# A change to a kernel

A Trainium2 kernel in raw Bass. Each change is traced through the code before it is run; then its result is given, and at the end why.

## The inputs

The reference program's inputs, by name, type and shape:

~~~text
L0_attn_x: float32 [4, 4096, 512]
L0_attn_Wq: float32 [512, 512]
L0_attn_bq: float32 [512]
L0_attn_Wk: float32 [512, 512]
L0_attn_bk: float32 [512]
L0_attn_Wv: float32 [512, 512]
L0_attn_bv: float32 [512]
L0_attn_Wo: float32 [512, 512]
L0_attn_bo: float32 [512]
L0_ffn_weight: float32 [512, 512]
L0_ffn_bias: float32 [512]
~~~

## The kernel

This version passes the check below. Parts that the changes do not touch are left out, as marked.

~~~python
from contextlib import ExitStack
import concourse.bass as bass
from concourse import mybir
F32 = mybir.dt.float32
F32R = mybir.dt.float32r
FP8 = mybir.dt.float8e4
ALU = mybir.AluOpType
ACT = mybir.ActivationFunctionType
AX_X = mybir.AxisListType.X
P = 128
NSEQ, LEN, D = 4, 4096, 512
HEADS, DH = 16, 32
G = D // P
HPG = P // DH
TILES = LEN // P
ROWS = NSEQ * P
BLOCK = 32
NBLK = D // BLOCK
# ... lines 19 to 23 left out
SEG = 4 + P
CARRY = 3
# ... lines 26 to 36 stand in the diff
def tile_of(stage):
    name, n = stage
    if name in ("xd", "f") or stage == ("o", 3):
        return -1
    return 1 if name == "x" else 0
def count(tile, n, per=4):
    return tile * per + n + 1
def build(nc, x, wq, wk, wv, wo, wf, bq, bk, bv, bo, bf, consts, out):
    ctx = ExitStack()
    with ctx:
        def sb(name, shape, dt=F32):
            return ctx.enter_context(nc.sbuf_tensor(name, shape, dt))
        def ps(name, shape):
            return ctx.enter_context(nc.psum_tensor(name, shape, F32))
        def sem(name):
            return ctx.enter_context(nc.semaphore(name))
        w_hi = {m: sb(f"w{m}_hi", [P, G, D], F32R) for m in "qkvof"}
# ... lines 54 to 59 stand in the diff
        bias_o = sb("bias_o", [P, D])
        bias_f = sb("bias_f", [P, D])
        ident = sb("ident", [P, P])
        causal = sb("causal", [P, P])
        den_sel = sb("den_sel", [P, G, DH])
# ... lines 65 to 67 left out
        in_seq = sb("in_seq", [P, NSEQ, SEG])
        x_in = sb("x_in", [P, NSEQ, D])
# ... lines 70 to 72 left out
        exp_t = sb("exp_t", [P, 2, ROWS])
        KT = sb("KT", [P, G, NSEQ, SEG])
        QT = sb("QT", [P, G, ROWS])
        V = sb("V", [P, NSEQ, D])
        kc = sb("kc", [P, G, NSEQ, SEG])
        den = sb("den", [P, P])
        rinv = sb("rinv", [P, P])
        rinv_hi = sb("rinv_hi", [P, P], F32R)
# ... lines 81 to 87 stand in the diff
        o_buf = sb("o_buf", [P, 2, D])
        q8 = sb("q8", [P, NSEQ, D], FP8)
        amax = sb("amax", [P, NSEQ, NBLK])
        xs = sb("xs", [P, NSEQ, NBLK])
        rxs = sb("rxs", [P, NSEQ, NBLK])
        xd = sb("xd", [P, D])
# ... lines 94 to 108 left out
        state_bank = ps("state_bank", [P, NSEQ, G, DH])
        score_bank = [ps(f"score{j}", [P, G, P]) for j in range(HPG)]
# ... lines 111 to 115 left out
        x_in_loaded = [sem(f"x_in_loaded{n}") for n in range(NSEQ)]
        x_res_loaded = [sem(f"x_res_loaded{n}") for n in range(NSEQ)]
# ... lines 118 to 121 left out
        w_lo_set = sem("w_lo_set")
        wf_quantised = sem("wf_quantised")
        wf_tr = sem("wf_tr")
        wf_hi_set = sem("wf_hi_set")
        wf_lo_set = sem("wf_lo_set")
# ... lines 127 to 132 left out
        k_mm = sem("k_mm")
        q_mm = sem("q_mm")
# ... lines 135 to 140 left out
        st_mm = sem("st_mm")
# ... lines 142 to 144 left out
        xT_hi_set = sem("xT_hi_set")
        k_clamped = sem("k_clamped")
# ... lines 147 to 158 stand in the diff
        f_normed = sem("f_normed")
        seen = {n: sem(f"seen_{n}") for n in norms}
# ... lines 161 to 163 left out
        k_set = sem("k_set")
        scanned = sem("scanned")
        kc_set = sem("kc_set")
        q_set = sem("q_set")
# ... lines 168 to 172 left out
        qn_set = sem("qn_set")
# ... lines 174 to 179 left out
        q8_set = sem("q8_set")
# ... lines 181 to 183 left out
        rstd_set = {n: sem(f"rstd_set_{n}") for n in norms}
        kcq_set = [sem("kcq_set_pool"), sem("kcq_set_dve")]
# ... lines 186 to 192 stand in the diff
        N_SMALL = 7
        wf_bank = [work[0], work[1]]
        freed = {"x": (xT_set, 4), "v": (v_set, 4), "kn": (kn_set, 4), "o": (o_biased, 4), "xd": (xdT_set, 4),
                 "f": (f_biased, 4), "att": (oT_set, 4), "den": (den_clamped, 1)}
        def wait_apart(engine, semaphore, value):
            engine.wait_ge(semaphore, value)
            engine.sem_inc(passed, 1)
        def bank(stage):
            return work[BANK_OF[stage]]
        def by_group(flat):
            return flat.rearrange("p (g t) -> p g t", g=G)
        def had_before(stage, here, before):
            at = STAGES.index(stage)
            for back in range(1, at + len(STAGES) + 1):
                turns, other = (at - back) // len(STAGES), STAGES[(at - back) % len(STAGES)]
# ... lines 208 to 213 stand in the diff
            return flat.rearrange("p (b t) -> p b t", b=NSEQ)
        def kcq(ops, g):
            return ops.tensor_tensor(tokens(kc, g), tokens(kc, g), by_seq(QT[:, g, :]), ALU.mult)
        block = ctx.enter_context(nc.Block())
        @block.sync
        def _(sp):
# ... lines 220 to 243 left out
            def load(dst, src, signal):
                sp.dma_start(dst, src).then_inc(signal, 16)
# ... lines 246 to 259 left out
            load(x_res[:, 0, :], consts[:, 3 * P:3 * P + D], small_loaded)
            load(minus_low[:], consts[:, 3 * P + D:3 * P + D + 4], small_loaded)
            for dst, src in ((bias_v, bv), (bias_o, bo), (bias_f, bf)):
                load(dst[:], src.to_broadcast([P, D]), small_loaded)
# ... lines 264 to 267 left out
            turn(TILES, True, False, False)
            for place, s in enumerate(f_place_free):
# ... lines 270 to 282 stand in the diff
                    nc.tensor.matmul(dst, st_hi(c), mv_lo(c), start=False, stop=False)
                    last = nc.tensor.matmul(dst, st_lo(c), mv_hi(c), start=False, stop=(c == G - 1))
                return last
            def by_feature(m, g):
                cols = slice(g * P, (g + 1) * P)
                return product3(score_bank[g][:].rearrange("p g t -> p (g t)"),
# ... lines 289 to 293 left out
            def transposes(stage, src):
                for g in range(G):
                    last = nc.tensor.transpose(bank(stage)[:, g * P:(g + 1) * P], src(g), ident[:])
                return last
            def wf_transposes(g):
                if g < 2:
                    pe.wait_ge(wf_quantised, 4)
                else:
                    pe.wait_ge(wf_lo_set, g - 1)
                for c in range(G):
                    last = nc.tensor.transpose(wf_bank[g % 2][:, c * P:(c + 1) * P], A[:, c, g, :], ident[:])
                last.then_inc(wf_tr, 1)
# ... lines 306 to 308 left out
            def turn(i, here, before):
                prev, cur, nxt = -1 in here, 0 in here, 1 in here
                first = isinstance(i, int) and i == 0
                def k(g):
                    if cur:
                        if g == 0:
                            pe.wait_ge(xT_set, count(i, 3))
                            weights(i, "k")
# ... lines 317 to 333 stand in the diff
                        pe.wait_ge(kcq_set[0], count(i, 1, 2))
                        pe.wait_ge(kcq_set[1], count(i, 1, 2))
                        for g in range(G):
                            for b in range(NSEQ):
                                last = nc.tensor.matmul(bank(("den", 0))[b * DH:(b + 1) * DH, 0:P], den_sel[:, g, :],
                                                        kc[:, g, b, SEG - P:SEG], start=(g == 0), stop=(g == G - 1))
                        last.then_inc(den_mm, 1)
                def spread():
                    if cur:
                        if first:
                            pe.wait_ge(sel_set, 1)
                        pe.wait_ge(rden_set, count(i, 0, 1))
                        for g in range(G):
                            for b in range(NSEQ):
                                rows = slice(b * DH, (b + 1) * DH)
                                last = nc.tensor.matmul(score_bank[b][:, g, :], bc_sel[rows, g, :], rden[rows, :],
                                                        start=True, stop=True)
                                if g == G - 1:
                                    last.then_inc(bc_mm, 1)
# ... lines 353 to 359 stand in the diff
                                rows = slice(j * DH, (j + 1) * DH)
                                last = nc.tensor.matmul(score_bank[j][:, g, :], KT[rows, g, b, SEG - P:SEG],
                                                        QT[rows, g, cols], start=True, stop=True)
                                if g == G - 1:
# ... lines 364 to 398 stand in the diff
                                last = nc.tensor.matmul(state_bank[j * DH:(j + 1) * DH, b, g, :], Kn[:, feats],
                                                        V[:, b, feats], start=False, stop=True,
                                                        skip_group_check=True)
# ... lines 402 to 423 stand in the diff
                if prev:
                    o(i - 1, 3)
# ... lines 426 to 435 left out
                if first:
# ... lines 437 to 440 left out
                if first:
                    wf_transposes(2)
# ... lines 443 to 461 stand in the diff
                attend(1)
# ... lines 463 to 469 stand in the diff
                attend(2)
                state(2)
                kn(3)
# ... lines 473 to 476 left out
                attend(3)
                state(3)
            pe.wait_ge(ident_loaded, 16)
            for b in range(NSEQ):
                found = had_before(("x", b), {1}, set())
                if found:
                    pe.wait_ge(xT_set, count(0, found[0][1]))
# ... lines 484 to 494 left out
        def _(act):
            def high(m):
                act.wait_ge(w_loaded[m], 16)
                nc.scalar.copy(w_hi[m][:], STAGE[m]).then_inc(w_hi_set, 1)
            def wf_high(g):
                act.wait_ge(wf_tr, g + 1)
                nc.scalar.copy(w_hi["f"][:, g, :], wf_bank[g % 2][:]).then_inc(wf_hi_set, 1)
            def selectors():
                act.wait_ge(small_loaded, 16 * N_SMALL)
                nc.scalar.copy(bc_sel[:].rearrange("p g c -> p (g c)"), x_res[:, 0, :]).then_inc(sel_set, 1)
            def x_hi(tile, b):
                act.wait_ge(x_tr, count(tile, b))
                nc.scalar.copy(xT_hi[:, :, b * P:(b + 1) * P], by_group(bank(("x", b))[:])).then_inc(xT_hi_set, 1)
            def norm(tile, n, b, dst, src):
                act.wait_ge(rstd_set[n], count(tile, b))
                return nc.scalar.activation(dst, src, ACT.Identity, bias=shift[n][:, b:b + 1],
                                            scale=rs[n][:, b:b + 1])
            def x_norm(tile, b):
                if b > 0:
                    act.wait_ge(x_tr, count(tile, b - 1))
                elif not (isinstance(tile, int) and tile == 0):
                    act.wait_ge(x_tr, count(tile - 1, 3))
# ... lines 517 to 531 stand in the diff
                def k(g):
                    if cur:
                        if g >= 2:
                            added = (k_set, count(i, g - 2))
                        elif first:
# ... lines 537 to 562 stand in the diff
                    norm(tile, "r", b, o_buf[:, b % 2, :], x_res[:, b, :]).then_inc(r_normed, 1)
                def xd_hi(b):
                    if prev:
                        act.wait_ge(xd_tr, count(i - 1, b))
                        nc.scalar.copy(xdT_hi[b % 2], by_group(bank(("xd", b))[:])).then_inc(xdT_hi_set, 1)
# ... lines 568 to 592 stand in the diff
                xd_hi(2)
# ... lines 594 to 601 stand in the diff
                    wf_high(3)
                    selectors()
                xd_hi(3)
                if nxt:
# ... lines 606 to 642 stand in the diff
                if b == 1:
                    high("k")
# ... lines 645 to 651 left out
        def _(dve):
            def low(m):
                dve.wait_ge(w_hi_set, 1 + W_ORDER.index(m))
                nc.vector.tensor_tensor(w_lo[m][:], STAGE[m], w_hi[m][:].bitcast(F32),
                                        ALU.subtract).then_inc(w_lo_set, 1)
                dve.wait_ge(w_lo_set, 1 + W_ORDER.index(m))
            def wf_low(g):
                dve.wait_ge(wf_hi_set, 1 + g)
                nc.vector.tensor_tensor(w_lo["f"][:, g, :], wf_bank[g % 2][:], w_hi["f"][:, g, :].bitcast(F32),
                                        ALU.subtract).then_inc(wf_lo_set, 1)
            def quantise_wf():
# ... lines 663 to 681 left out
            def stats(tile, n, b, src):
# ... lines 683 to 686 left out
                nc.vector.tensor_scalar(ve[n][:, b:b + 1], mv[n][:, b, 1:2], LN_EPS, None,
                                        ALU.add).then_inc(var_set[n], 1)
# ... lines 689 to 691 left out
            def x_lo(tile, b):
                dve.wait_ge(xT_hi_set, count(tile, b))
                cols = slice(b * P, (b + 1) * P)
                nc.vector.tensor_tensor(xT_lo[:, :, cols], by_group(bank(("x", b))[:]),
# ... lines 696 to 710 stand in the diff
                        if first and g == 0:
                            dve.wait_ge(carry_zeroed, 1)
                            dve.wait_ge(seq_set, 2)
                        nc.vector.tensor_tensor_scan(kc[:, g, :, :].rearrange("p b t -> p (b t)"),
                                                     in_seq[:].rearrange("p b t -> p (b t)"),
                                                     KT[:, g, :, :].rearrange("p b t -> p (b t)"),
                                                     0.0, ALU.mult, ALU.add).then_inc(scanned, 1)
                        dve.wait_ge(scanned, count(i, g))
                        nc.vector.tensor_copy(KT[:, g, :, CARRY], kc[:, g, :, SEG - 1]).then_inc(kc_set, 1)
                def product(g):
                    if cur:
                        dve.wait_ge(q_set, count(i, g))
                        dve.wait_ge(kc_set, count(i, g))
                        kcq(nc.vector, g).then_inc(kcq_set[1], 1)
                def v_bias(b):
                    if cur:
                        dve.wait_ge(v_mm, count(i, b))
                        nc.vector.tensor_tensor(V[:, b, :], bank(("v", b))[:], bias_v[:], ALU.add).then_inc(v_set, 1)
                def invert():
                    if cur:
                        dve.wait_ge(den_mm, count(i, 0, 1))
                        nc.vector.tensor_scalar(den[:], bank(("den", 0))[:, 0:P], DEN_EPS, None,
                                                ALU.max).then_inc(den_clamped, 1)
                        dve.wait_ge(den_clamped, count(i, 0, 1))
                        nc.vector.reciprocal(rinv[:], den[:]).then_inc(den_inverted, 1)
# ... lines 736 to 738 left out
                        nc.vector.scalar_tensor_tensor(rden[:], rinv_hi[:].bitcast(F32), minus_low[:, 0:1], rinv[:],
                                                       ALU.mult, ALU.add).then_inc(rden_set, 1)
                def divide(b):
                    if cur:
                        dve.wait_ge(bc_mm, count(i, b))
                        cols = slice(b * P, (b + 1) * P)
                        nc.vector.tensor_tensor(QT[:, :, cols], score_bank[b][:], QT[:, :, cols],
                                                ALU.mult).then_inc(qn_set, 1)
                def mask(b):
                    if cur:
                        for j in range(HPG):
                            dve.wait_ge(score_mm, count(i, b * HPG + j, 16))
                            nc.vector.tensor_tensor(A[:, j, :, :], score_bank[j][:],
                                                    causal[:].unsqueeze(1).to_broadcast([P, G, P]),
                                                    ALU.mult).then_inc(a_set, 1)
                def o_lo(b):
                    if cur:
                        dve.wait_ge(oT_hi_set, count(i, b))
                        nc.vector.tensor_tensor(oT_lo[:], by_group(bank(("att", b))[:]), oT_hi[:].bitcast(F32),
                                                ALU.subtract).then_inc(oT_set, 1)
                def o_bias(tile, b):
                    dve.wait_ge(o_mm, count(tile, b))
                    nc.vector.tensor_tensor(o_buf[:, b % 2, :], bank(("o", b))[:], bias_o[:],
                                            ALU.add).then_inc(o_biased, 1)
                    dve.wait_ge(o_biased, count(tile, b))
                    stats(tile, "o", b, o_buf[:, b % 2, :])
                def r_stats(tile, b):
                    dve.wait_ge(r_set, count(tile, b))
                    stats(tile, "r", b, x_res[:, b, :])
                def quantise(tile, b):
# ... lines 769 to 779 left out
                    nc.vector.tensor_tensor(q8[:, b, :].rearrange("p (n k) -> p n k", k=BLOCK), zb,
                                            rxs[:, b, :].unsqueeze(2).to_broadcast([P, NBLK, BLOCK]),
                                            ALU.mult, saturate=False).then_inc(q8_set, 1)
                def xd_lo(b):
                    if prev:
                        dve.wait_ge(xdT_hi_set, count(i - 1, b))
                        nc.vector.tensor_tensor(xdT_lo[b % 2], by_group(bank(("xd", b))[:]),
                                                xdT_hi[b % 2].bitcast(F32), ALU.subtract).then_inc(xdT_set, 1)
                def f_bias(b):
                    if prev:
                        dve.wait_ge(f_mm, count(i - 1, b))
                        if b < 3:
                            stores = (i - 1) * F_PLACE.count(F_PLACE[b]) + b // 2
                            dve.wait_ge(f_place_free[F_PLACE[b]], 16 * (1 + stores))
                        nc.vector.tensor_tensor(f_out[b], bank(("f", b))[:], bias_f[:], ALU.add).then_inc(f_biased, 1)
                def f_stats(b):
# ... lines 796 to 804 stand in the diff
                if prev:
# ... lines 806 to 829 stand in the diff
                    x_stats(i + 1, 0)
                phi_q(1)
                f_bias(1)
                f_stats(1)
                xd_lo(2)
                if first:
                    wf_low(0)
                    wf_low(1)
                    low("v")
# ... lines 839 to 842 left out
                if nxt:
# ... lines 844 to 846 left out
                if first:
                    wf_low(2)
                    wf_low(3)
# ... lines 850 to 871 stand in the diff
                    x_lo(i + 1, 1)
                o_lo(1)
# ... lines 874 to 899 stand in the diff
            x_lo(0, 2)
            x_lo(0, 3)
# ... lines 902 to 907 left out
        def _(pool):
            def rstd(tile, n, b):
                pool.wait_ge(var_set[n], count(tile, b))
                nc.gpsimd.tensor_tensor(rs[n][:, b:b + 1], ve[n][:, b:b + 1], minus_half[:],
                                        ALU.pow).then_inc(rs_set[n], 1)
                wait_apart(pool, rs_set[n], count(tile, b))
                nc.gpsimd.tensor_scalar(shift[n][:, b:b + 1], mv[n][:, b, 0:1], rs[n][:, b:b + 1], -1.0,
                                        ALU.mult, ALU.mult).then_inc(rstd_set[n], 1)
            def turn(i, prev, cur, nxt):
                def residual(tile, b):
                    pool.wait_ge(x_res_loaded[b], 16 * count(tile, 0, 1))
                    pool.wait_ge(o_normed, count(tile, b))
                    nc.gpsimd.tensor_tensor(x_res[:, b, :], x_res[:, b, :], o_buf[:, b % 2, :],
                                            ALU.add).then_inc(r_set, 1)
                def dequantise(tile, b):
                    if b > 0:
                        pool.wait_ge(xd_tr, count(tile, b - 1))
                    else:
                        pool.wait_ge(f_place_free[2], 16 * (tile + 1))
                    wait_apart(pool, q8_set, count(tile, b))
                    nc.gpsimd.tensor_tensor(xd[:].rearrange("p (n k) -> p n k", k=BLOCK),
                                            q8[:, b, :].rearrange("p (n k) -> p n k", k=BLOCK),
                                            xs[:, b, :].unsqueeze(2).to_broadcast([P, NBLK, BLOCK]),
                                            ALU.mult).then_inc(xd_set, 1)
                def product(g):
                    if cur:
                        pool.wait_ge(kc_set, count(i, g))
                        pool.wait_ge(q_set, count(i, g))
                        kcq(nc.gpsimd, g).then_inc(kcq_set[0], 1)
                def output(b):
                    if prev:
                        pool.wait_ge(f_normed, count(i - 1, b))
                        nc.gpsimd.tensor_tensor(f_out[b], f_out[b], x_res[:, b, :],
# ... lines 941 to 960 stand in the diff
                output(1)
                if nxt:
                    rstd(i + 1, "x", 2)
# ... lines 964 to 973 stand in the diff
                    residual(i, 0)
                    rstd(i, "r", 0)
# ... lines 976 to 983 stand in the diff
            nc.gpsimd.memset(KT[:, :, :, 0:SEG - P], 0.0).then_inc(carry_zeroed, 1)
            nc.gpsimd.memset(minus_half[:], -0.5)
            nc.gpsimd.memset(rinv[:], 0.0).then_inc(seq_set, 1)
            pool.wait_ge(seq_set, 2)
            for b in range(NSEQ):
                rstd(0, "x", b)
            pool.wait_ge(w_lo_set, 1 + W_ORDER.index("v"))
            nc.gpsimd.memset(S[:], 0.0).then_inc(state_zeroed, 1)
# ... lines 992 to 996 left out
def shape_constants(np):
# ... lines 998 to 1001 left out
    low = np.zeros((P, 4), np.float32)
    for p in range(P):
        for g in range(G):
            for part in (0, HEADS):
                gather[p, g, part + g * HPG + p // DH] = 1.0
        s = p % DH
        spread[p, s % HEADS // HPG, s % HPG * DH:(s % HPG + 1) * DH] = 1.0
        low[p] = -1.0 if s >= HEADS else 0.0
    return np.concatenate([ident, causal, gather.reshape(P, -1), spread.reshape(P, -1), low], axis=1)
def kernel(L0_attn_x, L0_attn_Wq, L0_attn_bq, L0_attn_Wk, L0_attn_bk, L0_attn_Wv, L0_attn_bv,
           L0_attn_Wo, L0_attn_bo, L0_ffn_weight, L0_ffn_bias):
    import numpy as np
    import concourse.bacc as bacc
# ... lines 1015 to 1020 stand in the diff
        return np.ascontiguousarray(np.asarray(v).reshape(G, P).T)
# ... lines 1022 to 1028 stand in the diff
        "consts": shape_constants(np),
    }
    nc = bacc.Bacc("TRN2", target_bir_lowering=False, num_devices=1)
    args = [nc.dram_tensor(f"in_{n}", a.shape, F32, kind="ExternalInput").ap() for n, a in arrays.items()]
    out = nc.dram_tensor("out", (NSEQ, LEN, D), F32, kind="ExternalOutput").ap()
# ... lines 1034 to 1036 left out
~~~

## The check

Each version is built for the chip and then run in the instruction-level simulator with its race detector on. The run must end, and the outputs must be finite and agree with the reference within bounds. A version can fail by a data race, a semaphore race, a deadlock, NaN or inf, wrong values, a read of memory that it has not written, or a refusal by the build. The simulator fills memory that was never written with NaN and refuses most reads of bytes that still belong to an earlier tile.

## Change 1, to the kernel above

~~~diff
--- before.py
+++ after.py
@@ -26,11 +26,11 @@
 W0, W1, W2 = range(3)
 BANK_ORDER = [
     (("o", 3), W0), (("xd", 0), W1), (("f", 0), W2), (("xd", 1), W1), (("f", 1), W0), (("xd", 2), W1),
-    (("f", 2), W2), (("xd", 3), W1), (("den", 0), W0), (("v", 0), W2), (("kn", 0), W1), (("f", 3), W0),
-    (("v", 1), W1), (("x", 0), W2), (("att", 0), W0), (("kn", 1), W2),
-    (("v", 2), W1), (("o", 0), W2), (("x", 1), W0), (("att", 1), W1), (("kn", 2), W0),
-    (("v", 3), W2), (("o", 1), W0), (("x", 2), W1), (("att", 2), W2), (("kn", 3), W1),
-    (("x", 3), W0), (("o", 2), W1), (("att", 3), W0),
+    (("f", 2), W2), (("xd", 3), W1), (("v", 0), W0), (("den", 0), W2), (("kn", 0), W1), (("f", 3), W0),
+    (("v", 1), W1), (("v", 2), W2), (("v", 3), W0), (("x", 0), W1), (("att", 0), W2),
+    (("kn", 1), W0), (("o", 0), W1), (("x", 1), W0), (("att", 1), W2),
+    (("kn", 2), W1), (("o", 1), W0), (("x", 2), W1), (("att", 2), W2),
+    (("kn", 3), W0), (("x", 3), W1), (("o", 2), W0), (("att", 3), W2),
 ]
 BANK_OF = dict(BANK_ORDER)
 STAGES = [stage for stage, _ in BANK_ORDER]
@@ -54,6 +54,8 @@
         w_lo = {m: sb(f"w{m}_lo", [P, G, D], F32R) for m in "qkvof"}
         bias_q = sb("bias_q", [P, G])
         bias_k = sb("bias_k", [P, G])
+        bias_q_plus_1 = sb("bias_q_plus_1", [P, G])
+        bias_k_plus_1 = sb("bias_k_plus_1", [P, G])
         minus_bias_q = sb("minus_bias_q", [P, G])
         minus_bias_k = sb("minus_bias_k", [P, G])
         bias_v = sb("bias_v", [P, D])
@@ -81,7 +83,8 @@
         rden = sb("rden", [P, P], F32R)
         Kn = sb("Kn", [P, D])
         A = sb("A", [P, HPG, G, P])
-        S = sb("S", [P, NSEQ, G, P])
+        S = sb("S", [P, NSEQ, G, DH])
+        past_att = sb("past_att", [P, NSEQ, HPG, P])
         oT_hi = sb("oT_hi", [P, G, P], F32R)
         oT_lo = sb("oT_lo", [P, G, P], F32R)
         x_res = sb("x_res", [P, NSEQ, D])
@@ -147,12 +150,13 @@
         q_clamped = sem("q_clamped")
         k_exp = sem("k_exp")
         q_exp = sem("q_exp")
-        k_act = sem("k_act")
-        q_act = sem("q_act")
         kn_set = sem("kn_set")
         oT_hi_set = sem("oT_hi_set")
         xdT_hi_set = sem("xdT_hi_set")
         s_set = sem("s_set")
+        past_mm = sem("past_mm")
+        past_set = sem("past_set")
+        seeded = sem("seeded")
         xn_set = sem("xn_set")
         o_normed = sem("o_normed")
         r_normed = sem("r_normed")
@@ -186,7 +190,7 @@
         r_set = sem("r_set")
         xd_set = sem("xd_set")
         out_set = sem("out_set")
-        STAGE = {"k": V[:], "q": QT[:], "v": S[:].rearrange("p b g t -> p b (g t)"),
+        STAGE = {"k": V[:], "q": QT[:], "v": past_att[:].rearrange("p b j t -> p b (j t)"),
                  "o": kc[:].rearrange("p g b t -> p (g b t)")[:, 0:G * D].rearrange("p (g d) -> p g d", g=G)}
         W_DRAM = {"k": wk, "q": wq, "v": wv, "o": wo}
         W_ORDER = "kqov"
@@ -208,6 +212,13 @@
                 if BANK_OF[other] == BANK_OF[stage] and tile_of(other) in (before if turns else here):
                     return other, turns
             return None
+        def take(engine, i, stage, here, before):
+            found = had_before(stage, here, before)
+            if found is None:
+                return
+            other, turns = found
+            reader, per = freed[other[0]]
+            engine.wait_ge(reader, count(i + turns + tile_of(other), other[1], per))
         def tokens(t, g):
             return t[:, g, :, SEG - P:SEG]
         def by_seq(flat):
@@ -270,13 +281,6 @@
                 sp.wait_ge(s, 16 * (1 + F_PLACE.count(place) * TILES))
         @block.tensor
         def _(pe):
-            def take(i, stage, here, before):
-                found = had_before(stage, here, before)
-                if found is None:
-                    return
-                other, turns = found
-                reader, per = freed[other[0]]
-                pe.wait_ge(reader, count(i + turns + tile_of(other), other[1], per))
             def product3(dst, st_hi, st_lo, mv_hi, mv_lo):
                 for c in range(G):
                     nc.tensor.matmul(dst, st_hi(c), mv_hi(c), start=(c == 0), stop=False)
@@ -317,17 +321,17 @@
                         by_feature("k", g).then_inc(k_mm, 1)
                 def q(g):
                     if cur:
-                        pe.wait_ge(k_act, count(i, g))
+                        pe.wait_ge(k_set, count(i, g))
                         weights(i, "q")
                         by_feature("q", g).then_inc(q_mm, 1)
                 def v(b):
                     if cur:
-                        take(i, ("v", b), here, before)
+                        take(pe, i, ("v", b), here, before)
                         weights(i, "v")
                         by_row("v", b, xT_hi, xT_lo, slice(b * P, (b + 1) * P)).then_inc(v_mm, 1)
                 def denominators():
                     if cur:
-                        take(i, ("den", 0), here, before)
+                        take(pe, i, ("den", 0), here, before)
                         if first:
                             pe.wait_ge(wf_lo_set, G)
                             pe.wait_ge(small_loaded, 16 * N_SMALL)
@@ -353,7 +357,7 @@
                 def scores(b):
                     if cur:
                         if b == 0:
-                            pe.wait_ge(qn_set, count(i, 3))
+                            pe.wait_ge(past_set, count(i, HPG - 1))
                         cols = slice(b * P, (b + 1) * P)
                         for g in range(G):
                             for j in range(HPG):
@@ -364,35 +368,40 @@
                                     last.then_inc(score_mm, 1)
                 def kn(b):
                     if cur:
-                        take(i, ("kn", b), here, before)
+                        take(pe, i, ("kn", b), here, before)
                         transposes(("kn", b), lambda g: KT[:, g, b, SEG - P:SEG]).then_inc(kn_tr, 1)
-                def attend(b):
-                    if cur:
-                        take(i, ("att", b), here, before)
+                def past_products():
+                    if cur:
                         if first:
                             pe.wait_ge(state_zeroed, 1)
                         else:
-                            pe.wait_ge(s_set, count(i - 1, b))
-                        att = by_group(bank(("att", b))[:])
-                        for g in range(G):
-                            nc.tensor.matmul(att[:, g, :], S[:, b, g, :], QT[:, g, b * P:(b + 1) * P],
-                                             start=(g == 0), stop=False, skip_group_check=True)
+                            pe.wait_ge(s_set, count(i - 1, 0, 1))
+                        wait_apart(pe, qn_set, count(i, 3))
+                        for b in range(NSEQ):
+                            for g in range(G):
+                                for j in range(HPG):
+                                    rows = slice(j * DH, (j + 1) * DH)
+                                    last = nc.tensor.matmul(score_bank[j][g * DH:(g + 1) * DH, b, :], S[rows, b, g, :],
+                                                            QT[rows, g, b * P:(b + 1) * P], start=True, stop=True)
+                        last.then_inc(past_mm, 1)
+                def attend(b):
+                    if cur:
                         pe.wait_ge(a_set, count(i, b * HPG + HPG - 1, 16))
                         pe.wait_ge(v_set, count(i, b))
-                        for g in range(G):
-                            for j in range(HPG):
+                        pe.wait_ge(seeded, count(i, b))
+                        att = by_group(bank(("att", b))[:])
+                        for j in range(HPG):
+                            for g in range(G):
                                 feats = slice((g * HPG + j) * DH, (g * HPG + j + 1) * DH)
-                                last = nc.tensor.matmul(att[j * DH:(j + 1) * DH, g, :], V[:, b, feats],
+                                last = nc.tensor.matmul(att[g * DH:(g + 1) * DH, j, :], V[:, b, feats],
                                                         A[:, j, g, :], start=False, stop=True,
                                                         skip_group_check=True)
                         last.then_inc(att_mm, 1)
                 def state(b):
                     if cur:
                         pe.wait_ge(kn_set, count(i, b))
-                        if b > 0:
-                            pe.wait_ge(s_set, count(i, b - 1))
-                        elif not first:
-                            pe.wait_ge(s_set, count(i - 1, NSEQ - 1))
+                        if b == 0 and not first:
+                            pe.wait_ge(s_set, count(i - 1, 0, 1))
                         for g in range(G):
                             for j in range(HPG):
                                 feats = slice((g * HPG + j) * DH, (g * HPG + j + 1) * DH)
@@ -402,22 +411,22 @@
                         last.then_inc(st_mm, 1)
                 def x_transposes(b):
                     if nxt:
-                        take(i, ("x", b), here, before)
+                        take(pe, i, ("x", b), here, before)
                         pe.wait_ge(xn_set, count(i + 1, b))
                         transposes(("x", b), lambda g: xn[:, g * P:(g + 1) * P]).then_inc(x_tr, 1)
                 def o(tile, b):
-                    take(i, ("o", b), here, before)
+                    take(pe, i, ("o", b), here, before)
                     pe.wait_ge(oT_set, count(tile, b))
                     weights(i, "o")
                     by_row("o", b, oT_hi, oT_lo, slice(0, P)).then_inc(o_mm, 1)
                 def xd_transposes(b):
                     if prev:
-                        take(i, ("xd", b), here, before)
+                        take(pe, i, ("xd", b), here, before)
                         pe.wait_ge(xd_set, count(i - 1, b))
                         transposes(("xd", b), lambda g: xd[:, g * P:(g + 1) * P]).then_inc(xd_tr, 1)
                 def f(b):
                     if prev:
-                        take(i, ("f", b), here, before)
+                        take(pe, i, ("f", b), here, before)
                         pe.wait_ge(xdT_set, count(i - 1, b))
                         by_row("f", b, xdT_hi[b % 2], xdT_lo[b % 2], slice(0, P)).then_inc(f_mm, 1)
                 k(0)
@@ -443,19 +452,21 @@
                     wf_transposes(3)
                 f(2)
                 xd_transposes(3)
+                v(0)
                 denominators()
-                v(0)
                 kn(0)
+                f(3)
                 spread()
-                f(3)
+                v(1)
+                past_products()
+                v(2)
                 scores(0)
-                v(1)
+                v(3)
                 x_transposes(0)
                 attend(0)
                 state(0)
                 kn(1)
                 scores(1)
-                v(2)
                 if cur:
                     o(i, 0)
                 x_transposes(1)
@@ -463,7 +474,6 @@
                 state(1)
                 kn(2)
                 scores(2)
-                v(3)
                 if cur:
                     o(i, 1)
                 x_transposes(2)
@@ -517,15 +527,14 @@
                 norm(tile, "x", b, xn[:], x_in[:, b, :]).then_inc(xn_set, 1)
             def turn(i, prev, cur, nxt):
                 first = isinstance(i, int) and i == 0
-                def feature_map(m, g, dst, mm, added, clamped, exp_done, done):
-                    bias, minus_bias = {"q": (bias_q, minus_bias_q), "k": (bias_k, minus_bias_k)}[m]
+                def clamped_exp(m, g, mm, added, clamped, exp_done):
+                    minus_bias = {"q": minus_bias_q, "k": minus_bias_k}[m]
                     act.wait_ge(mm, count(i, g))
                     if added is not None:
                         act.wait_ge(*added)
                     y = score_bank[g][:].rearrange("p g t -> p (g t)")
                     nc.scalar.activation(exp_t[:, g % 2, :], y, ACT.Relu, bias=minus_bias[:, g:g + 1],
                                          scale=-1.0).then_inc(clamped, 1)
-                    nc.scalar.activation(dst, by_seq(y), ACT.Relu, bias=bias[:, g:g + 1]).then_inc(done, 1)
                     act.wait_ge(clamped, count(i, g))
                     nc.scalar.activation(exp_t[:, g % 2, :], exp_t[:, g % 2, :], ACT.Exp,
                                          scale=-1.0).then_inc(exp_done, 1)
@@ -537,26 +546,38 @@
                             added = None
                         else:
                             added = (q_set, count(i - 1, g + 2))
-                        feature_map("k", g, tokens(KT, g), k_mm, added, k_clamped, k_exp, k_act)
+                        clamped_exp("k", g, k_mm, added, k_clamped, k_exp)
                 def q(g):
                     if cur:
                         added = (q_set, count(i, g - 2)) if g >= 2 else (k_set, count(i, g + 2))
-                        feature_map("q", g, by_seq(QT[:, g, :]), q_mm, added, q_clamped, q_exp, q_act)
+                        clamped_exp("q", g, q_mm, added, q_clamped, q_exp)
                 def kn(b):
                     if cur:
                         act.wait_ge(kn_tr, count(i, b))
+                        if b > 0:
+                            act.wait_ge(st_mm, count(i, b - 1))
+                        elif not first:
+                            act.wait_ge(st_mm, count(i - 1, NSEQ - 1))
                         nc.scalar.copy(Kn[:], bank(("kn", b))[:]).then_inc(kn_set, 1)
                 def o_hi(b):
                     if cur:
                         act.wait_ge(att_mm, count(i, b))
                         nc.scalar.copy(oT_hi[:], by_group(bank(("att", b))[:])).then_inc(oT_hi_set, 1)
-                def state(b):
-                    if cur:
-                        act.wait_ge(st_mm, count(i, b))
-                        for j in range(HPG):
-                            rows = slice(j * DH, (j + 1) * DH)
-                            last = nc.scalar.copy(S[rows, b, :, rows], state_bank[rows, b, :, :])
-                        last.then_inc(s_set, 1)
+                def past(j):
+                    if cur:
+                        act.wait_ge(past_mm, count(i, 0, 1))
+                        nc.scalar.copy(past_att[:, :, j, :], score_bank[j][:]).then_inc(past_set, 1)
+                def seed(b):
+                    if cur:
+                        take(act, i, ("att", b), {0}, set())
+                        if b == 0:
+                            act.wait_ge(past_set, count(i, HPG - 1))
+                        nc.scalar.copy(bank(("att", b))[:],
+                                       past_att[:, b, :, :].rearrange("p j t -> p (j t)")).then_inc(seeded, 1)
+                def state():
+                    if cur:
+                        act.wait_ge(st_mm, count(i, NSEQ - 1))
+                        nc.scalar.copy(S[:], state_bank[:]).then_inc(s_set, 1)
                 def o_norm(tile, b):
                     norm(tile, "o", b, o_buf[:, b % 2, :], o_buf[:, b % 2, :]).then_inc(o_normed, 1)
                 def r_norm(tile, b):
@@ -568,25 +589,27 @@
                 def f_norm(b):
                     if prev:
                         norm(i - 1, "f", b, f_out[b], f_out[b]).then_inc(f_normed, 1)
+                k(0)
+                if first:
+                    high("q")
                 if prev:
                     o_norm(i - 1, 2)
-                k(0)
-                if first:
-                    high("q")
+                    r_norm(i - 1, 1)
                 xd_hi(0)
+                k(1)
+                if first:
+                    high("o")
+                if prev:
+                    o_norm(i - 1, 3)
+                k(2)
                 if prev:
                     r_norm(i - 1, 2)
-                    o_norm(i - 1, 3)
-                k(1)
-                if first:
-                    high("o")
-                k(2)
-                if prev:
-                    r_norm(i - 1, 3)
                 k(3)
                 if first:
                     high("v")
                 xd_hi(1)
+                if prev:
+                    r_norm(i - 1, 3)
                 f_norm(0)
                 q(0)
                 q(1)
@@ -594,8 +617,8 @@
                 if first:
                     wf_high(0)
                     wf_high(1)
+                f_norm(1)
                 q(2)
-                f_norm(1)
                 q(3)
                 if first:
                     wf_high(2)
@@ -606,37 +629,38 @@
                     x_norm(i + 1, 0)
                 kn(0)
                 f_norm(2)
+                for j in range(HPG):
+                    past(j)
+                seed(0)
+                f_norm(3)
                 if nxt:
                     x_hi(i + 1, 0)
                     x_norm(i + 1, 1)
                 o_hi(0)
-                state(0)
                 kn(1)
-                f_norm(3)
+                seed(1)
                 if nxt:
                     x_hi(i + 1, 1)
                     x_norm(i + 1, 2)
                 o_hi(1)
-                state(1)
+                kn(2)
                 if cur:
                     o_norm(i, 0)
-                kn(2)
-                if cur:
-                    r_norm(i, 0)
+                seed(2)
                 if nxt:
                     x_hi(i + 1, 2)
                     x_norm(i + 1, 3)
                 o_hi(2)
-                state(2)
                 kn(3)
                 if cur:
-                    o_norm(i, 1)
+                    r_norm(i, 0)
+                seed(3)
                 if nxt:
                     x_hi(i + 1, 3)
                 if cur:
-                    r_norm(i, 1)
+                    o_norm(i, 1)
                 o_hi(3)
-                state(3)
+                state()
             for b in range(NSEQ):
                 x_norm(0, b)
                 x_hi(0, b)
@@ -696,15 +720,17 @@
                                         xT_hi[:, :, cols].bitcast(F32), ALU.subtract).then_inc(xT_set, 1)
             def turn(i, prev, cur, nxt):
                 first = isinstance(i, int) and i == 0
-                def phi(dst, g, done, added):
-                    dve.wait_ge(done, count(i, g))
-                    nc.vector.tensor_tensor(dst, by_seq(exp_t[:, g % 2, :]), dst, ALU.add).then_inc(added, 1)
+                def phi(dst, g, bias_plus_1, exp_done, done):
+                    dve.wait_ge(exp_done, count(i, g))
+                    nc.vector.scalar_tensor_tensor(dst, by_seq(score_bank[g][:].rearrange("p g t -> p (g t)")),
+                                                   bias_plus_1[:, g:g + 1], by_seq(exp_t[:, g % 2, :]),
+                                                   ALU.add, ALU.max).then_inc(done, 1)
                 def phi_k(g):
                     if cur:
-                        phi(tokens(KT, g), g, k_exp, k_set)
+                        phi(tokens(KT, g), g, bias_k_plus_1, k_exp, k_set)
                 def phi_q(g):
                     if cur:
-                        phi(by_seq(QT[:, g, :]), g, q_exp, q_set)
+                        phi(by_seq(QT[:, g, :]), g, bias_q_plus_1, q_exp, q_set)
                 def scan(g):
                     if cur:
                         dve.wait_ge(k_set, count(i, g))
@@ -796,9 +822,6 @@
                     if prev:
                         dve.wait_ge(f_biased, count(i - 1, b))
                         stats(i - 1, "f", b, f_out[b])
-                if prev:
-                    quantise(i - 1, 1)
-                    r_stats(i - 1, 2)
                 phi_k(0)
                 if first:
                     low("q")
@@ -806,24 +829,28 @@
                     o_bias(i - 1, 3)
                 xd_lo(0)
                 if prev:
-                    quantise(i - 1, 2)
+                    quantise(i - 1, 1)
                 phi_k(1)
                 if first:
                     low("o")
+                if prev:
+                    r_stats(i - 1, 2)
                 scan(0)
+                phi_k(2)
+                if first:
+                    quantise_wf()
                 if prev:
                     r_stats(i - 1, 3)
-                phi_k(2)
-                if first:
-                    quantise_wf()
-                scan(1)
                 f_bias(0)
                 f_stats(0)
-                if prev:
-                    quantise(i - 1, 3)
+                scan(1)
+                if prev:
+                    quantise(i - 1, 2)
                 phi_k(3)
                 xd_lo(1)
                 scan(2)
+                if prev:
+                    quantise(i - 1, 3)
                 phi_q(0)
                 scan(3)
                 if nxt:
@@ -850,22 +877,23 @@
                     dve.wait_ge(small_loaded, 16 * N_SMALL)
                 f_bias(2)
                 xd_lo(3)
+                v_bias(0)
                 invert()
                 f_stats(2)
-                v_bias(0)
+                f_bias(3)
                 for b in range(NSEQ):
                     divide(b)
+                f_stats(3)
+                v_bias(1)
                 if nxt:
                     x_stats(i + 1, 3)
-                f_bias(3)
+                v_bias(2)
                 mask(0)
-                v_bias(1)
-                f_stats(3)
+                v_bias(3)
                 if nxt:
                     x_lo(i + 1, 0)
                 o_lo(0)
                 mask(1)
-                v_bias(2)
                 if cur:
                     o_bias(i, 0)
                 if nxt:
@@ -874,26 +902,26 @@
                 mask(2)
                 if cur:
                     r_stats(i, 0)
-                v_bias(3)
-                if cur:
                     o_bias(i, 1)
                 if nxt:
                     x_lo(i + 1, 2)
                 o_lo(2)
+                mask(3)
+                if nxt:
+                    x_lo(i + 1, 3)
                 if cur:
                     quantise(i, 0)
-                mask(3)
-                if nxt:
-                    x_lo(i + 1, 3)
+                o_lo(3)
                 if cur:
+                    o_bias(i, 2)
                     r_stats(i, 1)
-                    o_bias(i, 2)
-                o_lo(3)
             for b in range(NSEQ):
                 x_stats(0, b)
             x_lo(0, 0)
             x_lo(0, 1)
             dve.wait_ge(qk_bias_loaded, 16 * 2)
+            nc.vector.tensor_scalar(bias_q_plus_1[:], bias_q[:], 1.0, None, ALU.add)
+            nc.vector.tensor_scalar(bias_k_plus_1[:], bias_k[:], 1.0, None, ALU.add)
             nc.vector.tensor_scalar(minus_bias_q[:], bias_q[:], -1.0, None, ALU.mult)
             nc.vector.tensor_scalar(minus_bias_k[:], bias_k[:], -1.0, None, ALU.mult).then_inc(minus_set, 1)
             low("k")
@@ -941,20 +969,21 @@
                                                 ALU.add).then_inc(out_set, 1)
                 if prev:
                     residual(i - 1, 2)
+                    rstd(i - 1, "o", 3)
+                    dequantise(i - 1, 1)
                     rstd(i - 1, "r", 2)
-                    dequantise(i - 1, 1)
-                    rstd(i - 1, "o", 3)
                     residual(i - 1, 3)
                     rstd(i - 1, "r", 3)
                     rstd(i - 1, "f", 0)
                     dequantise(i - 1, 2)
                 output(0)
+                if prev:
+                    dequantise(i - 1, 3)
                 product(0)
                 if nxt:
                     rstd(i + 1, "x", 0)
                 product(1)
                 if prev:
-                    dequantise(i - 1, 3)
                     rstd(i - 1, "f", 1)
                 if nxt:
                     rstd(i + 1, "x", 1)
@@ -964,10 +993,10 @@
                 if prev:
                     rstd(i - 1, "f", 2)
                 output(2)
+                if prev:
+                    rstd(i - 1, "f", 3)
                 if nxt:
                     rstd(i + 1, "x", 3)
-                if prev:
-                    rstd(i - 1, "f", 3)
                 output(3)
                 if cur:
                     rstd(i, "o", 0)
@@ -976,8 +1005,8 @@
                     rstd(i, "o", 1)
                     residual(i, 1)
                     dequantise(i, 0)
+                    rstd(i, "o", 2)
                     rstd(i, "r", 1)
-                    rstd(i, "o", 2)
             nc.gpsimd.memset(in_seq[:], 1.0).then_inc(seq_set, 1)
             pool.wait_ge(seq_set, 1)
             nc.gpsimd.memset(in_seq[:, :, 0:SEG - P], 0.0)
@@ -1015,6 +1044,8 @@
     from concourse.bass_utils import run_bass_kernel_spmd
     def input_major(w):
         return np.ascontiguousarray(np.asarray(w).T.reshape(G, P, D).transpose(1, 0, 2))
+    def by_head_in_group(w):
+        return np.ascontiguousarray(np.asarray(w).T.reshape(G, HPG, DH, D).transpose(0, 2, 1, 3).reshape(P, HPG, D))
     def row(v):
         return np.asarray(v).reshape(1, D)
     def by_group(v):
@@ -1022,7 +1053,7 @@
     arrays = {
         "x": np.ascontiguousarray(L0_attn_x),
         "wq": input_major(L0_attn_Wq), "wk": input_major(L0_attn_Wk),
-        "wv": input_major(L0_attn_Wv), "wo": input_major(L0_attn_Wo),
+        "wv": input_major(L0_attn_Wv), "wo": by_head_in_group(L0_attn_Wo),
         "wf": np.ascontiguousarray(np.asarray(L0_ffn_weight).reshape(G, P, D).transpose(1, 0, 2).reshape(P, G * D)),
         "bq": by_group(L0_attn_bq), "bk": by_group(L0_attn_bk),
         "bv": row(L0_attn_bv), "bo": row(L0_attn_bo), "bf": row(L0_ffn_bias),
~~~

### Trace

1. Hunks in order.
- `BANK_ORDER`: new turn order and banks W0 to W2.
- New `bias_q_plus_1` and `bias_k_plus_1` [P,G]. `S` shrinks to [P,NSEQ,G,DH]; `past_att` [P,4,4,128] is new.
- Semaphores: `k_act` and `q_act` go; `past_mm`, `past_set` and `seeded` come. `STAGE["v"]` moves from `S` to `past_att`. `take` gains an engine argument.
- PE: `q` waits `k_set`; `scores(0)` waits `past_set`; `past_products` is new; `attend` adds onto a seed; `state` drops its per-b waits; calls move.
- ACT: `clamped_exp`, `kn` waits on `st_mm`, `past`, `seed`, one `state()`; the order of norms changes.
- DVE: `phi` reads the score bank; `quantise`, `r_stats`, `v_bias` and `o_bias` move.
- Pool: `rstd` and `dequantise` move. Host: `wo` is laid out by head in group.

2. Feature map. New `phi` computes max(y+b+1, exp(-relu(-(y+b)))). For y+b=2 it gives max(3,1)=3; for -2 it gives max(-1, 0.135)=0.135. That is elu+1, as before. One tensor input is in PSUM and one in SBUF, which is legal. The plus-1 biases are written on DVE before the op that carries `minus_set`, long before `phi_k(0)`, which also waits `k_exp`. The score bank is freed for `q(g)` by `pe.wait_ge(k_set, count(i, g))`.

3. Past products. `score_bank[j][g*DH:(g+1)*DH, b, :]` takes K rows of j and output quadrant g. Row tile j always writes bank j, so two row tiles never share a bank. Is the bank still read by `divide`? `wait_apart(pe, qn_set, count(i, 3))` covers all four divides. S holds [dk,dv] per (b,g), copied from `state_bank[:]`, same shape. In turn 0 `state_zeroed` comes after `w_lo_set` of "v", so `past(j)` cannot overwrite the staged `wv` before `low("v")` has read it.

4. Seed. ScalarE writes do not touch the written bits, and the Trainium skill's PSUM page says that a matmul without `first_mm` adds only where the bit is set. Which bits does att0 find? Bank W2 runs f0, f2, den0, v2, att0 to att3. v2 comes from `by_row`, a full product over the bank, so the bits of all 512 columns are set; att1 to att3 follow with start=False and clear nothing. The seed is added to properly. `take(act, i, ("att", b), {0}, set())` gives `v_set` count(i,2) for b=0 and `oT_set` count(i,b-1) afterwards. `pe.wait_ge(seeded, count(i, b))` closes the other side.

5. Layout. att partition is g*32+d, chunk j; `wo` goes to (G,DH,HPG,D) flattened to (P,HPG,D): partition g*32+d, chunk j. They agree.

6. State. Kn is rewritten only after `act.wait_ge(st_mm, count(i, b - 1))`. `state_bank` is read once after count(i,3); `state(0)` of the next turn waits `s_set` count(i-1,0,1)=i. The single increment per turn matches. Removing the waits for b>0 leaves PE alone on that bank within a turn.

7. Bank order against calls: v0 W0 takes f1; den0 W2 takes f2; kn0 W1 takes xd3; f3 W0 takes v0; v1 W1 takes kn0; v2 W2 takes den0; v3 W0 takes f3. DVE has `f_bias(2)`, `xd_lo(3)`, `v_bias(0)`, `invert`, `f_bias(3)`, the divides, then `v_bias(1)`: each waits on PE work issued by then. No cycle appears. The lines round `scores(3)` are left out.

8. Moved norms and `o_buf`. The buffer is [P,2,D], slot b%2. Tile t users of slot 1 are: `o_bias(t,1)` write, `o_norm(1)`, `residual(1)` read, `r_norm(1)` write (`norm(tile, "r", b, o_buf[:, b % 2, :], x_res[:, b, :])`), the consumer of `r_normed`, then `o_bias(t,3)` write. Before the change ACT ran `r_norm(i, 1)` inside turn i, and DVE opened the next turn with `quantise(i-1, 1)`, ahead of `o_bias(i-1, 3)`.

9. After the change, turn i with prev: ACT runs `k(0)`, `o_norm(i-1, 2)`, `r_norm(i-1, 1)`. DVE runs `phi_k(0)`, `o_bias(i-1, 3)`, `xd_lo(0)`, and only then `quantise(i-1, 1)`. Is there an edge from `r_norm(i-1,1)` to `o_bias(i-1,3)`? `o_bias` waits only `dve.wait_ge(o_mm, count(tile, b))`. The increment comes from PE `o(i-1, 3)`, which needs its bank (o2 in W0, `o_biased`), `oT_set` count(i-1,3) and weights: all DVE or load signals from before. `phi_k(0)` waits `k_exp` count(i,0), raised by ACT in `k(0)`, ahead of both norms, so it orders neither. `quantise` would have carried the order but now comes later.

10. Could the other direction be ordered? `r_norm(i-1,1)` waits `rstd_set["r"]` count(i-1,1), which Pool raises after `r_stats(i-1,1)` on DVE, the last DVE call of turn i-1. That precedes `o_bias(i-1,3)`. `o_norm(i-1,2)` waits statistics of `o_bias(2)`, earlier too. No edge runs either way: with i=1, ACT writes `o_buf[:,1,:]` for r of row block 1 while DVE may write the same 2048 bytes per partition for o of block 3.

11. Values also break. The body of `quantise` is left out, but `r_norm` has no other output than `o_buf`; if it reads slot 1 there, it now comes after `o_bias(3)` has written it. No order of the two writes keeps both contents.

12. Slot 0: `quantise(i, 0)` stands before `o_bias(i, 2)`, and `r_norm(2)` follows `residual(2)` through `rstd_set`. That slot is clean.

13. Weighing: the seeding, state and layout changes hold up. The fault is in the reordering, on the first turn with prev, on every schedule for the detector: two engines write `o_buf[:,1,:]` with no ordering semaphore. Wrong values would follow, but the unordered pair should be met first. The forecast is a data race.

Verdict before the run: it fails with a data race (chance of passing: 5 in 100).

### Result

The version failed with a data race.

~~~text
PsumBankConflict: PSUM bank conflict (core 0): PE WRITE(work0) and the earlier Activation READ(work0) both use PSUM bank 0, partitions 0-31, and nothing orders them: the earlier instruction is Activation instruction #31 and engine PE is only synchronized with Activation instructions through #26.
Prior Instruction I-2328 : ACT TensorCopy wait:S[wf_tr]>=3 out=[dt.float32r@wf_hi_set+1024:[[2048, 128], [1, 512]]] in=[dt.float32@work0_set:[[512, 128], [1, 512]]]  update:S[wf_hi_set]++1
Current Instruction I-381 :  PE Matmult wait:S[w_lo_set]>=4 out=[dt.float32@work0_set:[[512, 128], [1, 512]]] in=[dt.float32r@wv_hi_set:[[2048, 128], [1, 512]], dt.float32r@xT_hi_set:[[2048, 128], [1, 128]]] start_tensor_calc=True stop_tensor_calc=False tile_size=(128, 128) tile_position=(0, 0) 
~~~

## Trying a fix

The PE write of work0 is `v(0)` in turn 0, waiting only for S[w_lo_set]>=4. Activation #31 is `wf_high(2)`, reading `wf_bank[0]`, or `work[0]`, after S[wf_tr]>=3; PE knows Activation through #26. Formerly `denominators()` ran first and its `pe.wait_ge(wf_lo_set, G)` covered both staging banks. The change puts `v(0)` on W0 ahead of that wait, and `take` knows nothing of `wf_bank`. The wait must precede `v(0)`; there it still covers `kn(0)` on W1. A like slip of order is step 9's: `o_bias(i - 1, 3)` overwrites `o_buf[:, 1, :]` with nothing after `r_norm(i - 1, 1)`, since `quantise(i - 1, 1)`, whose left-out body likely waits on `r_normed` and reads that slot, moved behind it. It must stand before that `o_bias`.

~~~diff
--- before.py
+++ after.py
@@ -327,4 +327,6 @@
                 def v(b):
                     if cur:
+                        if first and b == 0:
+                            pe.wait_ge(wf_lo_set, G)
                         take(pe, i, ("v", b), here, before)
                         weights(i, "v")
@@ -334,5 +336,4 @@
                         take(pe, i, ("den", 0), here, before)
                         if first:
-                            pe.wait_ge(wf_lo_set, G)
                             pe.wait_ge(small_loaded, 16 * N_SMALL)
                         pe.wait_ge(kcq_set[0], count(i, 1, 2))
@@ -827,8 +828,7 @@
                     low("q")
                 if prev:
+                    quantise(i - 1, 1)
                     o_bias(i - 1, 3)
                 xd_lo(0)
-                if prev:
-                    quantise(i - 1, 1)
                 phi_k(1)
                 if first:
~~~

`wf_low(2)` and `wf_low(3)` follow their `wf_high` reads and precede `v_bias(0)` on DVE, so the earlier wait orders both readers and closes no cycle. `quantise(i - 1, 1)` needs ACT's `k(0)`, `o_norm(i - 1, 2)` and `r_norm(i - 1, 1)`, none of which needs `o_bias(i - 1, 3)`. No count or space changes. The risk is in left-out bodies, aliased buffers and the PE order round `q`, which the first fault may have hidden; success is still more likely. Chance of passing: 77 in 100.

The patched version failed with a data race.

~~~text
RaceCondition: Single-core race (core 0)
WRITE(o_buf) without proper synchronization with prior op READ(o_buf) which is DVE instruction #113, but this WRITE is only synchronized with DVE instructions through #112.
Prior Instruction I-2951 : DVE TensorTensor out=[dt.float8e4@q8_set:[[2048, 128], [1, 512]]] in=[dt.float32@o_buf_set:[[1024, 128], [1, 512]], dt.float32@rxs_set:[[64, 128], [1, 16], [0, 32]]] op=AluOpType.mult  update:S[q8_set]++1
Current Instruction I-2955 : DVE TensorTensor wait:S[o_mm]>=3 out=[dt.float32@o_buf_set:[[1024, 128], [1, 512]]] in=[dt.float32@work0_set:[[512, 128], [1, 512]], dt.float32@bias_o_set:[[512, 128], [1, 512]]] op=AluOpType.add  update:S[o_biased]++1
~~~

### A second try, on top of the first

The run shows that the first faults are gone and another shows that they hid. In turn 0, I-2951, the last op of `quantise(i, 0)`, is DVE instruction #113: it reads slot 0 of `o_buf` and raises S[q8_set]. I-2955 is the write in `o_bias(i, 2)`; its only wait, S[o_mm]>=3, leaves it synchronized with DVE instructions through #112. Program order on DVE does not order the write after the read. The change removed `mask(3)` and `r_stats(i, 1)` from between the two calls, where a wait had likely carried the order; `o_lo(3)` and `o_mm` do not. The first patch made the same pair with `quantise(i - 1, 1)` and `o_bias(i - 1, 3)` in slot 1. `o_bias` has to wait for `q8_set` of b - 2, which serves both places.

~~~diff
--- before.py
+++ after.py
@@ -785,4 +785,6 @@
                                                 ALU.subtract).then_inc(oT_set, 1)
                 def o_bias(tile, b):
+                    if b >= 2:
+                        dve.wait_ge(q8_set, count(tile, b - 2))
                     dve.wait_ge(o_mm, count(tile, b))
                     nc.vector.tensor_tensor(o_buf[:, b % 2, :], bank(("o", b))[:], bias_o[:],
~~~

Each awaited `q8_set` count comes from a `quantise` issued earlier on DVE itself, so the wait cannot deadlock, and the next increment comes after it on the same engine. For b of 0 and 1, the path through `dequantise`, `xd_tr` and `f(3)` on PE already orders the earlier tile's reads. No space is added. Turn 0 was almost over; later turns, with `prev` set, have not been checked, and there another missing wait between DVE ops may show. Chance of passing: 77 in 100.

The patched version passed the check.

The passing run confirms that the combined patch satisfies the check; the patched version was not run on a chip. It cures both reported faults. The second try says that "the first faults are gone", but the first try's run stopped in turn 0, so it showed that only for the pair in work0, not for slot 1. The repair gives up `v(0)` overlapping the last `wf_low` steps in turn 0, and the changed place of `quantise(i - 1, 1)`. No run tested that move alone. The tries guessed at the left-out body of `quantise` and at what carried the old order before `o_bias(i, 2)`.

## Why change 1 failed

The rule comes from the messages and the Trainium skill's PSUM page: two engines in one bank and quadrant need an order. Before the change, the wait in `denominators()` supplied it. A chip can be harmed: the page gives `PSUM_COLLISION` with wrong data, and `v(0)` may overwrite group 2 before it is read.

The second message adds a rule for the check: an engine's write over bytes that its own earlier compute instruction reads also needs a semaphore path or an explicit drain. Adjacent calls on DVE give none. The wait on `q8_set` supplies it; no run shown tells whether a chip would be harmed by that pair without it.

The trace in hindsight. The forecast was right, but by a wrong cause: steps 8 to 11 and 13 rest on `o_buf` slot 1, while the reported pair is in work0 on turn 0.

Step 7 decided the miss. "v0 W0 takes f1" holds only in turns with prev; on turn 0 the last writer of work0 is `wf_transposes(2)`, and `wf_bank` was never traced.

Step 13 is false in placing the fault "on the first turn with prev" and in "the unordered pair should be met first"; turn 0 failed before any turn with prev. Step 12 is false in "That slot is clean": it checked the order of the calls, and the first try's run found the slot 0 read and write unordered on DVE.

The slot 1 race follows from the printed lines but no run reported it. Step 11 left open whether `quantise` reads `o_buf`; the first try's result shows that it does. The patched version passes with the lines of steps 4 to 6 unchanged.

To carry over. When a change reorders calls or reassigns PSUM banks, list every user of each bank on the first turn, including set-up work outside the bank table, and check which wait used to come first. Do the same for each reused SBUF slot, where for compute instructions the check asks for a semaphore path, direct or through other waits, or an explicit drain, even when the read and the later write are on one engine.
